# A change to a kernel

A Trainium2 kernel in Tile. Each change is traced through the code before it is run; then its result is given, and at the end why.

## The inputs

The reference program's inputs, by name, type and shape:

~~~text
L0_attn_x: float32 [4, 512, 1024]
L0_ffn_W_base: float32 [1024, 1024]
L0_ffn_b_base: float32 [1024]
L0_ffn_W_gate: float32 [8, 1024]
L0_ffn_A: float32 [8, 16, 1024]
L0_ffn_B: float32 [8, 1024, 16]
L1_attn_wq_a: float32 [256, 1024]
L1_attn_q_a_ln_w: float32 [256]
L1_attn_wq_b: float32 [4096, 256]
L1_attn_wkv_a: float32 [128, 1024]
L1_attn_kv_a_ln_w: float32 [64]
L1_attn_wkv_b: float32 [6144, 64]
L1_attn_wo: float32 [1024, 4096]
L1_ffn_W: float32 [1024, 1024]
L1_ffn_b: float32 [1024]
L1_ffn_A: float32 [8, 16, 1024]
L1_ffn_B: float32 [8, 1024, 16]
L1_ffn_router_W: float32 [8, 1024]
L1_ffn_router_b: float32 [8]
~~~

## The kernel

This version passes the check below. Parts that the changes do not touch are left out, as marked.

~~~python
import math
from contextlib import ExitStack
import concourse.bass as bass
import concourse.tile as tile
from concourse import mybir
from concourse.masks import make_causal_mask, make_identity
from concourse._compat import with_exitstack
F32 = mybir.dt.float32
FR = mybir.dt.float32r
AF = mybir.ActivationFunctionType
ALU = mybir.AluOpType
AX = mybir.AxisListType
PSUM = bass.MemoryType.PSUM
DRAM = bass.MemoryType.DRAM
P = 128
NB, S, D = 4, 512, 1024
NT = NB * S // P
TPB = S // P
ND = D // P
E, R = 8, 16
ER = E * R
H, NOPE, ROPE, VD, KVR, QR = 32, 64, 64, 128, 64, 256
HG = 8
NG = H // HG
HQ = 4
Q_START, Q_END = 34 + 144 + 1, S - 1
LORA_SCALE = 32 / 16
# ... lines 28 to 34 stand in the diff
KINDS = ("b11", "t1", "t2", "b22", "t3", "b21", "t4")
@with_exitstack
def block_kernel(ctx: ExitStack, tc: tile.TileContext, a: dict, out: bass.AP):
    nc = tc.nc
    V, A, G, T = nc.vector, nc.scalar, nc.gpsimd, nc.tensor
    const = ctx.enter_context(tc.tile_pool(name="const", bufs=1))
    small = ctx.enter_context(tc.tile_pool(name="small", bufs=3))
    dram = ctx.enter_context(tc.tile_pool(name="scratch", bufs=1, space=DRAM))
    xpool = tc.tile_pool(name="xres", bufs=1, side="right")
    xp = xpool.__enter__()
    x = xp.tile([P, NT, D], F32, name="x")
    x_in = a["x"].rearrange("(t p) d -> p t d", p=P)
    for j in range(TPB):
        for n in range(NB):
            t = n * TPB + j
            nc.sync.dma_start(out=x[:, t, :], in_=x_in[:, t, :])
    first = const.tile([P, 1], F32, name="first")
    V.memset(first, 1.0)
    A.activation(first, first, AF.Sqrt)
    epsilons = {}
    for eps in (1e-5, 1e-6):
        epsilons[eps] = const.tile([P, 1], F32, name=f"eps{len(epsilons)}")
        V.memset(epsilons[eps], eps)
    ident = const.tile([P, P], F32, name="ident")
    make_identity(nc, ident)
# ... lines 60 to 71 stand in the diff
        root = small.tile([P, n], F32, name="root")
        rooted[0] = A.activation(root, v, AF.Sqrt, bias=epsilons[eps])
        y = small.tile([P, n], F32, name="y")
        V.reciprocal(y, root)
        t = small.tile([P, n], F32, name="nt")
        V.scalar_tensor_tensor(out=t, in0=y, scalar=-0.5, in1=y, op0=ALU.mult, op1=ALU.mult)
        V.scalar_tensor_tensor(out=t, in0=v, scalar=eps, in1=t, op0=ALU.add, op1=ALU.mult)
        y2 = small.tile([P, n], F32, name=name, bufs=bufs)
        V.scalar_tensor_tensor(out=y2, in0=t, scalar=1.5, in1=y, op0=ALU.add, op1=ALU.mult)
        return y2
    def statistics(xs, tag="", bufs=3, junk=()):
        n = len(xs)
        mv = small.tile([P, n, 2], F32, name=f"mv{tag}", bufs=bufs)
        for k, xt in enumerate(xs):
            if k < len(junk):
                nm = small.tile([P, 1], F32, name="nm")
                A.activation(junk[k], xt, AF.Identity, scale=-1.0 / D, accum_out=nm)
                sq = small.tile([P, 1], F32, name="sq")
                A.activation(junk[k], xt, AF.Square, bias=nm, accum_out=sq)
                V.tensor_scalar(mv[:, k, 0:1], nm, -1.0, None, ALU.mult)
                V.tensor_scalar(mv[:, k, 1:2], sq, 1.0 / D, None, ALU.mult)
                continue
            st = small.tile([P, 2, 6], F32, name="st")
            for c in range(2):
                V.bn_stats(st[:, c, :], xt[:, c * 512 : (c + 1) * 512])
            V.bn_aggr(mv[:, k, :], st)
        return mv, rsqrt(mv[:, :, 1], n, 1e-5, f"rstd{tag}", bufs)
    def statistic(mv, xt, k):
        st = small.tile([P, 2, 6], F32, name="st")
        for c in range(2):
            V.bn_stats(st[:, c, :], xt[:, c * 512 : (c + 1) * 512])
        V.bn_aggr(mv[:, k, :], st)
    def normalise(dst, xt, mv, rstd, k, eng=None):
        return (eng or V).tensor_scalar(dst, xt, mv[:, k, 0:1], rstd[:, k : k + 1], ALU.subtract, ALU.mult)
    def split_psum(hi, lo, src):
        A.copy(hi, src)
        V.tensor_tensor(lo, src, f32(hi), ALU.subtract)
    def matmul3(ps, ah, al, bh, bl, start, stop, **kw):
        T.matmul(ps, lhsT=al, rhs=bh, start=start, stop=False, **kw)
        T.matmul(ps, lhsT=ah, rhs=bl, start=False, stop=False, **kw)
        T.matmul(ps, lhsT=ah, rhs=bh, start=False, stop=stop, **kw)
    def transposed(h, pools, ptp, sums=None):
        hp_, lp_ = pools
        hi = hp_.tile([P, ND, P], FR, name="hTh")
        lo = lp_.tile([P, ND, P], FR, name="hTl")
        for half in range(2):
            pt = ptp.tile([P, 4, P], F32, name="pt")
            for c in range(4):
                ch = half * 4 + c
                T.transpose(pt[:, c, :], h[:, ch * P : (ch + 1) * P], ident)
            part = slice(half * 4, half * 4 + 4)
            split_psum(hi[:, part, :], lo[:, part, :], pt)
            if sums is not None:
                dst, r0, r1 = sums
                V.tensor_reduce(dst[:, part, :], pt[:, :, r0:r1], AX.X, ALU.add)
        return hi, lo
    def broadcast_rows(pool, src, n, name):
        t = pool.tile([P, n], F32, name=name)
        nc.sync.dma_start(out=t, in_=src.partition_broadcast(P))
        return t
    def load_split(pool, stage, src, shape, name, eng=None):
        raw = stage.tile(shape, F32, name="stage")
        nc.sync.dma_start(out=raw, in_=src)
        hi = pool.tile(shape, FR, name=f"{name}_h")
        lo = pool.tile(shape, FR, name=f"{name}_l")
        A.copy(hi, raw)
        split = (eng or V).tensor_tensor(lo, raw, f32(hi), ALU.subtract)
        if eng is G:
            behind_split[0] = split
        return hi, lo
    behind_split = [None]
# ... lines 143 to 148 stand in the diff
        hTAp = aside.enter_context(tc.tile_pool(name="a_hTA", bufs=1))
        WAp = aside.enter_context(tc.tile_pool(name="a_WA", bufs=NQA))
        hTA = hTAp.tile([P, GA, S], F32, name="hTA")
        hTB = hTBp.tile([P, GB, S], F32, name="hTB")
# ... lines 153 to 245 stand in the diff
            with tc.tile_pool(name="b_st", bufs=bufs, side="right") as stage:
                for ch in chunks:
# ... lines 248 to 260 stand in the diff
                if k % 2 and k // 2 < NB:
                    statistic(mv, x[:, k // 2 * TPB, :], k // 2)
            stats0 = {0: (mv, rsqrt(mv[:, :, 1], NB, 1e-5, "rstd", 3))}
            aside.close()
            hp = wpools.enter_context(tc.tile_pool(name="b_h", bufs=2, side="right"))
            w0q = wpools.enter_context(tc.tile_pool(name="b_wB", bufs=1, side="right"))
            load_w0(w0q, range(ND // 2, ND), 3, (G, G))
            early = []
            for n in range(2):
                early.append(hp.tile([P, D], F32, name="h"))
                done = normalise(early[n], x[:, n * TPB, :], *stats0[0], n)
# ... lines 272 to 277 stand in the diff
        po = [pop.tile([P, 512], F32, name="po") for _ in cols[part]]
        for chunks in (range(ND),) if not in_halves else (range(ND // 2), range(ND // 2, ND)):
            for ps, (c0, c1) in zip(po, cols[part]):
                for ch in chunks:
                    wh, wl = w[ch]
                    matmul3(ps[:, 0 : c1 - c0], hh[:, ch, :], hl[:, ch, :], wh[:, c0:c1],
                            wl[:, c0:c1], start=(ch == 0), stop=(ch == ND - 1),
                            skip_group_check=in_halves)
        return po
    def weigh(po, rw, ptp, wk):
        hw = wk.tile([P, E, R], F32, name="hw")
        V.tensor_tensor(hw, po[0][:, 0:ER].rearrange("p (e r) -> p e r", e=E),
                        rw.unsqueeze(2).to_broadcast([P, E, R]), ALU.mult)
        pt = ptp.tile([P, 4, P], F32, name="pt")
        T.transpose(pt[:, 0, :], hw.rearrange("p e r -> p (e r)"), ident)
        hwh = wk.tile([P, P], FR, name="hwh")
        hwl = wk.tile([P, P], FR, name="hwl")
        split_psum(hwh, hwl, pt[:, 0, :])
        return hwh, hwl
    def finish(xt, po, hw, cols, bt, to=None):
        at = 0
        first = cols[-1][1] - D
        for s, (c0, c1) in enumerate(cols):
            skip = first if s == 0 else 0
            n = c1 - c0 - skip
            matmul3(po[s][:, skip : c1 - c0], hw[0], hw[1], bt[0][:, at : at + n],
                    bt[1][:, at : at + n], start=False, stop=True, skip_group_check=True)
            done = V.tensor_tensor(xt[:, at : at + n], xt[:, at : at + n],
                                   po[s][:, skip : c1 - c0], ALU.add)
            if to is not None:
                nc.sync.dma_start(out=to[:, at : at + n], in_=xt[:, at : at + n])
            at += n
        return done
    LAST = slice(2, 3)
    order = [n * TPB + j for j in range(TPB) for n in range(NB)]
    x_d = [[dram.tile([P, 512], F32, name=f"x_d{t}_{k}") for k in range(2)] for t in range(NT)]
    rawp = ctx.enter_context(tc.tile_pool(name="raw", bufs=1))
    NA = QR + KVR + ROPE
    wA = []
    def split_shared(pool, ch):
        r = rawA[:, ch * NA : (ch + 1) * NA]
        h, l = (pool.tile([P, NA], FR, name=f"wA{ch}{k}") for k in "hl")
        A.copy(h, r)
        G.tensor_tensor(l, r, f32(h), ALU.subtract)
        wA.append((h, l))
    whole = [(kind, s) for kind in KINDS for s in range(2)
             if kind[0] == "b" and (s or kind == "b11")]
    w1_d = {(kind, s): dram.tile([P, 2 - ((kind, s) in whole), ND // 2, W1B], F32,
                                 name=f"w1_{kind}{s}") for kind in KINDS for s in range(2)}
    def fetch_w1(room, u):
        c, s = divmod(u, 2)
        for k in range(2):
            nc.sync.dma_start(out=room[:, 2 * k * W1B : 2 * (k + 1) * W1B],
                              in_=a["w1"][c + k * ND // 2][:, 2 * s * W1B : 2 * (s + 1) * W1B])
    def prepare_w1(room, u):
        c, s = divmod(u, 2)
        b11, b12, b21, b22 = (room[:, k * W1B : (k + 1) * W1B] for k in range(4))
        for kind, to, a0, a1 in (("t1", b11, b12, b11), ("b22", b22, None, None),
# ... lines 336 to 339 left out
            if a0 is not None:
                V.tensor_tensor(to, a0, a1, ALU.subtract)
            n = 4 + 2 * (len(kept) % 3)
            kept.append((kind, s, c))
            h, l = (room[:, (n + k) * W1B : (n + k + 1) * W1B].bitcast(FR) for k in range(2))
            A.copy(h, to)
            G.tensor_tensor(l, to, f32(h), ALU.subtract)
# ... lines 347 to 355 left out
    stats1, hts1, c1 = {}, {}, ExitStack()
    order1 = order[:1] + [1, 2] + [t for t in order[1:] if t not in (1, 2, 3)]
    order1.insert(6, 3)
    def turn1(s, ptp):
        h = hp1.tile([P, D], F32, name="h")
        n, j = divmod(order1[s], TPB)
        normalise(h, x[:, order1[s], :], *stats1[j], n)
        return transposed(h, (hTh1, hTl1), ptp)
    with tc.tile_pool(name="b_hTh", bufs=2) as hTh, \
            tc.tile_pool(name="b_hTl", bufs=2) as hTl, tc.tile_pool(name="b_w", bufs=1) as bwp, \
            tc.tile_pool(name="b_work", bufs=2) as wk, \
            tc.tile_pool(name="b_pt", bufs=2, space=PSUM) as ptp, \
            tc.tile_pool(name="b_po", bufs=6, space=PSUM) as pop:
        with tc.tile_pool(name="b_stB", bufs=1) as stage:
            b0h, b0l = load_split(bwp, stage, a["b0T"], [P, D], "b0", G)
        bias0 = broadcast_rows(bwp, a["b0"], D, "bias0")
        def route(lg):
            def best(values):
                m = small.tile([P, 1], F32, name="best")
                V.tensor_reduce(m, values, AX.X, ALU.max)
                eq = wk.tile([P, E], F32, name="eq")
                V.scalar_tensor_tensor(out=eq, in0=values, scalar=m, in1=rank,
                                       op0=ALU.is_equal, op1=ALU.mult)
                k = small.tile([P, 1], F32, name="key")
                V.tensor_reduce(k, eq, AX.X, ALU.max)
                one = wk.tile([P, E], F32, name="one")
# ... lines 382 to 384 left out
            rest = wk.tile([P, E], F32, name="rest")
            V.scalar_tensor_tensor(out=rest, in0=one1, scalar=NEG, in1=lg, op0=ALU.mult, op1=ALU.add)
            m2, one2 = best(rest)
            e2 = small.tile([P, 1], F32, name="e2")
            V.tensor_tensor(e2, m2, m1, ALU.subtract)
            A.activation(e2, e2, AF.Exp)
            w1 = small.tile([P, 1], F32, name="w1")
            V.tensor_scalar(w1, e2, 1.0, None, ALU.add)
            V.reciprocal(w1, w1)
            w2 = small.tile([P, 1], F32, name="w2")
            V.tensor_tensor(w2, e2, w1, ALU.mult)
            rw = wk.tile([P, E], F32, name="rw")
            V.tensor_scalar(rw, one1, w1, None, ALU.mult)
            V.scalar_tensor_tensor(out=rw, in0=one2, scalar=w2, in1=rw, op0=ALU.mult, op1=ALU.add)
            return rw
        def routed(po):
            lg = wk.tile([P, E], F32, name="lg")
            V.tensor_copy(lg, po[0][:, ER : ER + E])
            return route(lg)
        def turn0(s):
# ... lines 405 to 407 left out
            else:
                h = hp.tile([P, D], F32, name="h")
                normalise(h, x[:, t, :], *stats0[s // NB], s % NB)
            return transposed(h, (hTh, hTl), ptp)
        hts = {0: turn0(0), 1: turn0(1)}
        po = {0: base(hts[0], w0, W0_COLS, pop, slice(0, 3), True)}
# ... lines 414 to 416 left out
        for s, t in enumerate(order):
            if s + 1 < NT:
                po[s + 1] = base(hts[s + 1], w0, W0_COLS, pop, slice(0, 1))
            q, k = divmod(s, NB)
            hw = weigh(po[s], routed(po[s]), ptp, wk) if s + 1 < NT else hw_last
            if s + 1 < NT:
                po[s + 1] += base(hts[s + 1], w0, W0_COLS, pop, slice(1, 2))
            for i in range(NB):
# ... lines 425 to 427 left out
                if 1 <= Q < TPB:
                    if i == 0:
                        mvs0[Q] = small.tile([P, NB, 2], F32, name="mv", bufs=3)
                    with tc.issue_after(done.ins):
                        statistic(mvs0[Q], x[:, i * TPB + Q, :], i)
                    if i == NB - 1:
                        stats0[Q] = mvs0[Q], rsqrt(mvs0[Q][:, :, 1], NB, 1e-5, "rstd", 3)
            if s + 2 < NT:
                hts[s + 2] = turn0(s + 2)
            if s == NT - 1:
                hts1[1] = turn1(1, ptp)
            with tc.issue_after(behind_split[0].ins):
                G.tensor_tensor(x[:, t, :], x[:, t, :], bias0, ALU.add)
            if s == NT - 2:
                hw_last = weigh(po[s + 1], routed(po[s + 1]), ptp, wk)
            if s + 1 < NT:
                po[s + 1] += base(hts[s + 1], w0, W0_COLS, pop, LAST)
            if s == NT - 2:
                wpools.close()
                hTh1 = c1.enter_context(tc.tile_pool(name="c1_hTh", bufs=2, side="right"))
                hTl1 = c1.enter_context(tc.tile_pool(name="c1_hTl", bufs=2, side="right"))
                hp1 = c1.enter_context(tc.tile_pool(name="c1_h", bufs=2, side="right"))
                hts1[0] = turn1(0, ptp)
# ... lines 451 to 453 left out
            if s in (10, 11, 12, 13):
                kind, half = whole[s - 10]
                row, col = int(kind[1]) - 1, int(kind[2]) - 1
                at = (2 * half + col) * W1B
                with tc.issue_after(kept_x.ins):
                    nc.sync.dma_start(out=w1_d[kind, half][:, 0],
# ... lines 460 to 480 left out
    slots = [ctx.enter_context(tc.tile_pool(name="slots", bufs=1))] * 2
# ... lines 482 to 489 left out
    G.memset(causal, 0.0)
    make_causal_mask(nc, causal[:, S - P : S], -NEG)
    def fetch_query(qd):
        hs = slice(qd * HQ, (qd + 1) * HQ)
# ... lines 494 to 500 left out
        G.memset(wk_, 0.0)
        for c in range(2):
            nc.sync.dma_start(out=pe[:, c], in_=a["wqpT"][:, c, hs, :])
        for k in range(2):
            rows = slice(k * NOPE, (k + 1) * NOPE)
            pair = slice(qd * HQ + k, (qd + 1) * HQ, 2)
            nc.sync.dma_start(out=wqn[rows], in_=a["wqn"][:, pair, :])
            nc.sync.dma_start(out=wk_[rows, :, k * KVR : (k + 1) * KVR], in_=a["wk"][:, pair, :])
        return pe, wqn, wk_
    def prepare_query(fetched, psp, name="po"):
# ... lines 511 to 514 left out
        G.tensor_tensor(wl[:, :, :, NOPE:P], pe, f32(wh[:, :, :, NOPE:P]), ALU.subtract)
        ps = psp.tile([P, 2, HQ, KVR], F32, name=name)
        for c in range(2):
            for i in range(0, HQ, 2):
                T.matmul(ps[:, c, i : i + 2, :], lhsT=wqn[:, i // 2, c * P : (c + 1) * P],
                         rhs=wk_[:, i // 2, :], start=True, stop=True)
        split_psum(wh[:, :, :, 0:NOPE], wl[:, :, :, 0:NOPE], ps)
# ... lines 522 to 537 left out
    NU = len(units)
    queries, probs, pTs, contexts, wouts = {}, {}, {}, {}, {}
    lo_, hi_, mid = slice(NOPE, NOPE + 32), slice(NOPE + 32, P), slice(NOPE, P)
    def query(u, psp, name):
# ... lines 542 to 544 left out
        ps = psp.tile([P, S], F32, name=name)
        for c in range(2):
            matmul3(ps, wh[:, c, i % HQ, :], wl[:, c, i % HQ, :], q[:, 0, c, :], q[:, 1, c, :],
                    start=(c == 0), stop=(c == 1))
        queries[u] = ps
    def rotate_query(u):
        ps = queries[u]
        f = qp.tile([P, S], F32, name="qf")
        A.copy(f, ps)
        t2 = qp.tile([P, S], F32, name="t2", bufs=1)
        V.tensor_tensor(t2[lo_], ps[hi_], ropeT[hi_, 1, :], ALU.mult)
        V.tensor_tensor(t2[hi_], ps[lo_], ropeT[lo_, 1, :], ALU.mult)
        G.tensor_tensor(f[mid], f[mid], ropeT[mid, 0, :], ALU.mult)
        G.tensor_tensor(f[mid], f[mid], t2[mid], ALU.add)
        queries[u] = f
    def split_query(u):
# ... lines 561 to 564 left out
        G.tensor_tensor(l, f[:, P:S], f32(h), ALU.subtract)
        queries[u] = f, h, l
    wqs, batches = {}, {}
    with tc.tile_pool(name="c1_w", bufs=1, side="right") as wap, \
            tc.tile_pool(name="c1_work", bufs=2) as wk, \
            tc.tile_pool(name="c1_pt", bufs=2, space=PSUM) as ptp, \
            tc.tile_pool(name="c1_pq", bufs=3, space=PSUM) as pqp, \
            tc.tile_pool(name="c1_pn", bufs=2, space=PSUM) as pnp, \
            tc.tile_pool(name="c1_pw", bufs=1, space=PSUM) as pwp:
        for ch in range(1, ND):
            split_shared(wap, ch)
        qlnw = wk.tile([P, 2], F32, name="qlnw", bufs=1)
        nc.sync.dma_start(out=qlnw, in_=a["q_ln"].rearrange("(c p) -> p c", p=P))
        V.tensor_scalar(qlnw, qlnw, -SM_SCALE, None, ALU.mult)
        kvlnw = wk.tile([P, KVR], F32, name="kvlnw", bufs=1)
        nc.sync.dma_start(out=kvlnw, in_=a["kv_ln"].partition_broadcast(P))
        ropeN = wk.tile([P, 2, TPB, ROPE], F32, name="ropeN", bufs=1)
        nc.sync.dma_start(out=ropeN, in_=a["ropeN"])
        def project(s, hts):
# ... lines 584 to 590 left out
            junk = wk.tile([P, QR], F32, name="junk")
            A.activation(junk, pq[:, 0:QR], AF.Square, scale=QR ** -0.5, accum_out=ss[:, 0:1])
            A.activation(junk[:, 0:KVR], pq[:, QR : QR + KVR], AF.Square, scale=KVR ** -0.5,
                         accum_out=ss[:, 1:2])
            rs = rsqrt(ss, 2, 1e-6)
            qn = wk.tile([P, QR], F32, name="qn")
            kf = wk.tile([P, P], F32, name="kf")
            A.mul(qn, pq[:, 0:QR], rs[:, 0:1])
            V.scalar_tensor_tensor(out=kf[:, 0:KVR], in0=pq[:, QR : QR + KVR],
                                   scalar=rs[:, 1:2], in1=kvlnw, op0=ALU.mult, op1=ALU.mult)
            pe = QR + KVR
            half = ROPE // 2
            t1 = wk.tile([P, ROPE], F32, name="kt1")
            V.tensor_tensor(t1, pq[:, pe : pe + ROPE], ropeN[:, 0, j, :], ALU.mult)
            t2 = wk.tile([P, ROPE], F32, name="kt2")
            V.tensor_tensor(t2[:, 0:half], pq[:, pe + half : pe + ROPE],
                            ropeN[:, 1, j, 0:half], ALU.mult)
            V.tensor_tensor(t2[:, half:ROPE], pq[:, pe : pe + half],
                            ropeN[:, 1, j, half:ROPE], ALU.mult)
            V.tensor_tensor(kf[:, KVR:P], t1, t2, ALU.add)
            return qn, kf
        def keep(s, qk):
            qn, kf = qk
            b, j = divmod(order1[s], TPB)
            at = slice(j * P, (j + 1) * P)
            nc.sync.dma_start(out=k_d[b][:, j, :], in_=kf[:, 0:KVR])
            pn = pnp.tile([P, 3, P], F32, name="pn")
            for c in range(2):
                T.transpose(pn[:, c, :], qn[:, c * P : (c + 1) * P], ident)
            T.transpose(pn[:, 2, :], kf, ident)
            qT = wk.tile([P, 2, 2, P], FR, name="qT")
            for c in range(2):
                w = qlnw[:, c : c + 1]
                A.mul(qT[:, 0, c, :], pn[:, c, :], w)
                V.scalar_tensor_tensor(out=qT[:, 1, c, :], in0=pn[:, c, :], scalar=w,
                                       in1=f32(qT[:, 0, c, :]), op0=ALU.mult, op1=ALU.subtract)
            nc.sync.dma_start(out=q_d[b][:, :, :, at], in_=f32(qT))
            kT = wk.tile([P, 2, P], FR, name="kT")
            split_psum(kT[:, 0, :], kT[:, 1, :], pn[:, 2, :])
            nc.sync.dma_start(out=kT_d[b][:, :, at], in_=f32(kT))
            if j == 0:
                kF = wk.tile([P, P], F32, name="kF")
# ... lines 633 to 635 left out
        stats1[TPB - 1] = statistics([x[:, t, :] for t in order[-NB:]], "c", 4)
        for s in range(NT + 1):
            if s < NT:
                qk[s] = project(s, hts[s])
            if s + 2 < NT:
                hts[s + 2] = turn1(s + 2, ptp)
# ... lines 642 to 654 left out
    c1.close()
    xpool.__exit__(None, None, None)
    slots.append(ctx.enter_context(tc.tile_pool(name="slotC", bufs=1, side="right")))
    with ExitStack() as c2:
        wup = c2.enter_context(tc.tile_pool(name="c2_wout", bufs=1, side="right"))
        cxp = c2.enter_context(tc.tile_pool(name="c2_cx", bufs=2, side="right"))
        xsp = c2.enter_context(tc.tile_pool(name="c2_x", bufs=5, side="right"))
        pso = c2.enter_context(tc.tile_pool(name="c2_pso", bufs=1, space=PSUM, side="right"))
# ... lines 663 to 666 left out
        rdd = heads.enter_context(tc.tile_pool(name="c2_rdd", bufs=4, space=DRAM))
        psq = heads.enter_context(tc.tile_pool(name="c2_psq", bufs=1, space=PSUM))
        pss = heads.enter_context(tc.tile_pool(name="c2_pss", bufs=2, space=PSUM))
        pst = heads.enter_context(tc.tile_pool(name="c2_pst", bufs=2, space=PSUM))
        psv = heads.enter_context(tc.tile_pool(name="c2_psv", bufs=1, space=PSUM))
        OF = {3: 0, 2: 512, 1: 896, 0: 1152}
# ... lines 673 to 675 left out
        for t in turned_in:
            G.memset(t, 0.0)
        divided = {}
        def divisors(u, rs2):
# ... lines 680 to 684 left out
            for k in range(P // 32):
                at = slice(k * 32, (k + 1) * 32)
# ... lines 687 to 693 left out
        def scores(u):
# ... lines 695 to 703 left out
            for i in range(TPB - 1, -1, -1):
                n = (i + 1) * P
                ps = pss.tile([P, S], F32, name="pss")
                if i == 0:
                    T.matmul(ps[:, 0:n], lhsT=f[:, 0:P], rhs=kF, start=True, stop=True)
                else:
                    at = slice((i - 1) * P, i * P)
                    matmul3(ps[:, 0:n], h[:, at], l[:, at], kT[:, 0, 0:n], kT[:, 1, 0:n],
                            start=True, stop=True)
                to = p[:, OF[i] : OF[i] + n]
                turn_of[0] = V.tensor_tensor_reduce(out=to, in0=ps[:, 0:n], in1=causal[:, S - n : S], scale=1.0,
                                                    scalar=-NEG, op0=ALU.add, op1=ALU.min,
                                                    accum_out=mn[:, i : i + 1])
                A.activation(to, to, AF.Exp, bias=mn[:, i : i + 1], scale=-1.0,
# ... lines 718 to 725 left out
        def turn(u):
            p = probs.pop(u)
            pTs[u] = pT = tp.tile([P, 1280], F32, name="pT")
            for copy, js in ((A.copy, (0,)), (A.copy, (3, 1)), (V.tensor_copy, (2,))):
                ps = pst.tile([P, S], F32, name="pst")
                w = 0
                for j in js:
                    for i in range(j, TPB):
                        T.transpose(ps[:, w : w + P], p[:, OF[i] + j * P : OF[i] + (j + 1) * P], ident)
                        w += P
                copy(pT[:, AT[js[0]] : AT[js[0]] + w], ps[:, 0:w])
                yield
        def context(u):
# ... lines 739 to 742 left out
            ps = psv.tile([P, S], F32, name="psv")
            for j in range(TPB):
                w = S - j * P
                for n in range(2):
                    T.matmul(ps[n * KVR : (n + 1) * KVR, S - w : S], lhsT=k[:, j, :],
                             rhs=pTs[u + n][:, AT[j] : AT[j] + w], start=(j == 0),
                             stop=(j == TPB - 1))
            V.tensor_tensor(contexts[g, b][:, i // 2, :], ps, divided.pop(u), ALU.mult)
            del pTs[u], pTs[u + 1]
            yield
        def operands(parts, add, split):
            for part in parts:
                a11 = part(0, 0)
                yield split(a11)
                a12, a21, a22 = part(0, 1), part(1, 0), part(1, 1)
                s1 = add("s1", a21, a22, ALU.add)
                yield split(s1)
                s2 = add("s2", s1, a11, ALU.subtract)
                yield split(s2)
                s4 = add("s4", a12, s2, ALU.subtract)
                yield split(s4)
                yield split(add("s1", a11, a21, ALU.subtract))
                yield split(a12)
                yield split(a22)
        def adder(pool, width):
            def add(name, a0, a1, op):
# ... lines 769 to 771 left out
            return add
        def splitter(pool, width, name):
            def split(src):
                h = pool.tile([P, width, P], FR, name=f"{name}h", bufs=3)
                l = pool.tile([P, width, P], FR, name=f"{name}l", bufs=3)
                A.copy(h, src)
                G.tensor_tensor(l, src, f32(h), ALU.subtract)
# ... lines 779 to 786 left out
        def project(g, b):
# ... lines 788 to 791 left out
            for j in range(0, TPB, 2):
                at, xs, banks = {}, {}, {}
                for t, k in ((0, 0), (1, 1), (0, 1), (1, 0)):
                    at[t, k] = x_d[b * TPB + j + t][k]
                    xs[t, k] = xsp.tile([P, 512], F32, name="xs")
                    nc.sync.dma_start(out=xs[t, k], in_=at[t, k])
                for kind, bank, start, to, last in STEPS:
# ... lines 799 to 802 left out
                    with tc.issue_after(turn_of[0].ins):
                        if (more := next(outs, None)) is not None:
                            parts.append(more)
                    for c, (wh, wl) in enumerate(w[kind]):
                        matmul3(banks[bank], h[:, c, :], l[:, c, :], wh, wl,
                                start=start and c == 0, stop=c == HG // 4 - 1,
                                skip_group_check=True)
                        if c + 1 < HG // 4:
                            yield
                    turn_of[0] = V.tensor_tensor(xs[to], xs[to], banks[bank], ALU.add)
                    if last and (g, b) == (NG - 1, 0):
                        V.bn_stats(stats_d[j + to[0]][:, to[1], :], xs[to])
                    if last:
                        nc.sync.dma_start(out=at[to], in_=xs[to])
                    yield
        def fetch_output(g, pr):
            room = slot(2)
            wo = [room[:, k * D : (k + 1) * D] for k in range(2)]
            for k in range(2):
                nc.sync.dma_start(out=wo[k], in_=a["woT"][g * HG + 2 * pr + k])
            wv = room[:, 2 * D : 2 * D + 2 * KVR].rearrange("p (k d) -> p k d", k=2)
            nc.sync.dma_start(out=wv, in_=a["wv"][:, g * HG + 2 * pr : g * HG + 2 * pr + 2, :])
            return wo, wv
        def prepare_output(g, fetched):
# ... lines 827 to 830 left out
            def block(n, half, at):
# ... lines 832 to 834 left out
                for k in range(2):
                    T.matmul(po[at][k * KVR : (k + 1) * KVR, :], lhsT=wv[:, k, :],
                             rhs=wo[k][:, half * 512 : half * 512 + 512], start=True, stop=True)
                if half and n + 1 < len(prs):
                    fetched = fetch_output(g, prs[n + 1])
            def src(at):
                return po[at] if at in po else room[:, at, :]
            def kept(to, at):
                A.copy(room[:, to, :], po[at])
            def high(kind, at):
                n = len(wouts[g].setdefault(kind, []))
                h, l = (wup.tile([P, 512], FR, name=f"{kind}{n}{k}") for k in "hl")
                A.copy(h, src(at))
                wouts[g][kind].append((h, l))
            def low(kind, at):
                h, l = wouts[g][kind][-1]
                with tc.issue_after(turn_of[0].ins):
                    V.tensor_tensor(l, src(at), f32(h), ALU.subtract)
            def less(to, a0, a1):
                with tc.issue_after(turn_of[0].ins):
                    V.tensor_tensor(src(to), src(a0), src(a1), ALU.subtract)
# ... lines 856 to 949 left out
        def split_w1(kind, s, cs, eng):
            w = w1[kind, s]
            for c in cs:
                A.copy(w[:, 0, c], f32(w)[:, 1, c])
                eng.tensor_tensor(w[:, 1, c], f32(w)[:, 1, c], f32(w)[:, 0, c], ALU.subtract)
# ... lines 955 to 960 left out
        for u in range(NU + 3):
# ... lines 962 to 970 left out
            sc = scores(u) if u < NU else iter(())
            tn = turn(u - 1) if 0 < u <= NU else iter(())
            if u >= 3 and u % 2:
                cx = context(u - 3)
            advance(sc)
            advance(sc)
# ... lines 977 to 980 left out
            advance(sc)
            advance(sc)
# ... lines 983 to 997 left out
            if u < NU:
# ... lines 999 to 1006 left out
                if (g, b) == (NG - 1, NB - 1) and i == 1:
                    late = raw()
                    hs = {0: [late[:, (t + 1) * D : (t + 2) * D] for t in range(2)]}
                    load_x(0, hs[0])
                    nc.sync.dma_start(out=late[:, 0:D], in_=a["b1T"])
                if (g, b) == (NG - 1, NB - 1) and i in (4, 5):
                    load_w1("t" + "12"[i - 4], 0, (0, 2)[i - 4])
        heads.close()
        attn.close()
        advance(filler, 3)
        dp = ctx.enter_context(ExitStack())
        dp.enter_context(tc.manual_schedule(engines={e.engine for e in (T, V, A, G)}))
        w1p += [dp.enter_context(tc.tile_pool(name="d_w0", bufs=1))]
        abp = dp.enter_context(tc.tile_pool(name="d_a", bufs=1))
        splits = dp.enter_context(tc.tile_pool(name="d_split", bufs=3))
        ptp = dp.enter_context(tc.tile_pool(name="d_pt", bufs=2, space=PSUM))
        NP = NT // 2
        blocks, sums, roots, offs = {}, {}, {}, {}
        def fetch_h(q):
            hs[q] = [hp.tile([P, D], F32, name=f"h{t}") for t in range(2)]
            load_x(q, hs[q])
        def fetch_x(q, ts=range(2)):
            if 0 in ts:
                xo[q] = [xop.tile([P, D], F32, name=f"xo{t}") if q % 2 else
                         late[:, (t + 1) * D : (t + 2) * D] for t in range(2)]
            load_x(q, xo[q], ts)
        def root(mv, n):
            r = small.tile([P, n], F32, name="root")
            A.activation(r, mv[:, :, 1], AF.Sqrt, bias=epsilons[1e-5])
            return mv, r
        def scales(mv, r, n, tiles):
            v = mv[:, :, 1]
# ... lines 1039 to 1041 left out
            V.scalar_tensor_tensor(out=t, in0=y, scalar=-0.5, in1=y, op0=ALU.mult, op1=ALU.mult)
            V.scalar_tensor_tensor(out=t, in0=v, scalar=1e-5, in1=t, op0=ALU.add, op1=ALU.mult)
            y2 = small.tile([P, n], F32, name="y2d")
            V.scalar_tensor_tensor(out=y2, in0=t, scalar=1.5, in1=y, op0=ALU.add, op1=ALU.mult)
            off = small.tile([P, n], F32, name="off")
            V.scalar_tensor_tensor(out=off, in0=mv[:, :, 0], scalar=-1.0, in1=y2, op0=ALU.mult,
                                   op1=ALU.mult)
            for k, s in enumerate(tiles):
# ... lines 1050 to 1054 left out
        def turn1(q, half):
            for t in range(2):
                j = (2 * q + t) % TPB
                pt = ptp.tile([P, 4, P], F32, name="pt")
                for c in range(4):
                    ch = half * 4 + c
                    T.transpose(pt[:, c, :], hs[q][t][:, ch * P : (ch + 1) * P], ident)
                blocks[t, half] = abp.tile([P, ND // 2, P], F32, name=f"a{t}{half}")
                A.copy(blocks[t, half], pt)
                r0, r1 = max(Q_START - j * P, 0), min(Q_END - j * P, P)
                if r0 < r1:
                    if half == 0:
                        sums[j] = small.tile([P, ND, 1], F32, name=f"sum{j}")
                    V.tensor_reduce(sums[j][:, half * 4 : half * 4 + 4, :], pt[:, :, r0:r1], AX.X,
                                    ALU.add)
        def pair_sums(k):
            name, a0, a1, op = (("s1", (1, 0), (1, 1), ALU.add), ("s2", "s1", (0, 0), ALU.subtract),
                                ("s4", (0, 1), "s2", ALU.subtract),
                                ("s3", (0, 0), (1, 0), ALU.subtract))[k]
# ... lines 1074 to 1086 left out
        at, xs, banks = {}, {}, {}
        def fetch_last(j):
            for t, k in ((0, 0), (1, 1), (0, 1), (1, 0)):
                at[j + t, k] = x_d[(NB - 1) * TPB + j + t][k]
                xs[j + t, k] = xsp.tile([P, 512], F32, name="xs")
                nc.sync.dma_start(out=xs[j + t, k], in_=at[j + t, k])
        fetch_last(0)
        load_w1("b11", 0)
        mv = small.tile([P, TPB, 2], F32, name="mv")
        for s in range(TPB):
            V.bn_aggr(mv[:, s, :], stats_d[s])
        for n in range(14):
# ... lines 1099 to 1101 left out
            if n < 12:
                queue.append(next(outs))
            if start:
                banks[bank] = pso.tile([P, 512], F32, name=f"po{bank}")
            for c, (wh, wl) in enumerate(w[kind]):
                matmul3(banks[bank], h[:, c, :], l[:, c, :], wh, wl, start=start and c == 0,
                        stop=c == HG // 4 - 1, skip_group_check=True)
            if n == 0:
                mv, r = root(mv, TPB)
            to = xs[j + t, k]
# ... lines 1112 to 1138 left out
    hp = dp.enter_context(tc.tile_pool(name="d_h", bufs=1))
    w1r = dp.enter_context(tc.tile_pool(name="d_c", bufs=1, side="right"))
    xop = dp.enter_context(tc.tile_pool(name="d_x", bufs=1, side="right"))
    wk = dp.enter_context(tc.tile_pool(name="d_work", bufs=2, side="right"))
    acc = dp.enter_context(tc.tile_pool(name="d_acc", bufs=1, space=PSUM))
    lop = dp.enter_context(tc.tile_pool(name="d_lo", bufs=2, space=PSUM))
# ... lines 1145 to 1157 left out
    def mixture(sums):
# ... lines 1159 to 1162 left out
        part = wk.tile([P, E, ND], F32, name="part")
# ... lines 1164 to 1167 left out
        pr = ptp.tile([P, 4, P], F32, name="pt")
# ... lines 1169 to 1173 left out
        V.tensor_reduce(nmx, lg, AX.X, ALU.max, negate=True)
        ex = small.tile([P, E], F32, name="ex1")
        den = small.tile([P, 1], F32, name="den1")
        A.activation(ex, lg, AF.Exp, bias=nmx, accum_out=den)
        yield
        rden = small.tile([P, 1], F32, name="rden1")
# ... lines 1180 to 1185 left out
    def lora(q, t):
        for k in range(2):
            at = slice(k * 512, (k + 1) * 512)
            ps = lop.tile([P, 512], F32, name="lo")
# ... lines 1190 to 1193 left out
    def weighed(q, t):
# ... lines 1195 to 1198 left out
        pt = ptp.tile([P, 4, P], F32, name="pt")
# ... lines 1200 to 1209 left out
        at = slice(k * D // 4, (k + 1) * D // 4)
        G.tensor_tensor(xo[q][t][:, at], xo[q][t][:, at], bias1[:, at], ALU.add)
    def product(q, step, s, h, l):
        kind, bank, start, (t, half), _ = STEPS[step]
# ... lines 1214 to 1216 left out
        ps, w = banks[s, bank], w1[kind, s]
# ... lines 1218 to 1221 left out
        at = (2 * s + half) * W1B - (ER if s or half else 0)
        if (s, half) == (0, 1):
            at, skip = W1B, ER
            to = inputs[q][:, t, :]
# ... lines 1226 to 1229 left out
        to = xo[q][t][:, at : at + W1B - skip]
        V.tensor_tensor(to, to, ps[:, skip:W1B], ALU.add)
    def last_out(q, s):
        at = slice(0, 2 * W1B - ER) if s == 0 else slice(2 * W1B - ER, D)
# ... lines 1234 to 1246 left out
    mix, at_work = None, {}
# ... lines 1248 to 1250 left out
    for q in range(NP):
# ... lines 1252 to 1255 left out
        for step in range(7):
# ... lines 1257 to 1279 left out
            if more and q + 1 >= TPB // 2:
                if step == 1:
                    mv = small.tile([P, 2, 2], F32, name="mvd")
# ... lines 1283 to 1287 left out
                if step == 2:
                    mv, r = root(mv, 2)
# ... lines 1290 to 1331 left out
            if not odd and step == 6:
                mix = mixture(sums)
# ... lines 1334 to 1354 left out
def _laid_out(i):
    import numpy as np
    even_odd = np.concatenate([np.arange(0, ROPE, 2), np.arange(1, ROPE, 2)])
    half = ROPE // 2
# ... lines 1359 to 1405 left out
~~~

## The check

Each version is built for the chip and then run in the instruction-level simulator with its race detector on. The run must end, and the outputs must be finite and agree with the reference within bounds. A version can fail by a data race, a semaphore race, a deadlock, NaN or inf, wrong values, a read of memory that it has not written, or a refusal by the build. The simulator fills memory that was never written with NaN and refuses most reads of bytes that still belong to an earlier tile. Tile gives a tile its slot at its first write; tiles of one tag take their slots in the order in which the code first writes them, while other ready work may be reordered; a deadlock over slots is found when the kernel is built.

## Change 1, to the kernel above

~~~diff
--- before.py
+++ after.py
@@ -28,7 +28,7 @@
 MSCALE = 0.1 * 1.0 * math.log(128.0) + 1.0
 SM_SCALE = (NOPE + ROPE) ** (-0.5) * MSCALE * MSCALE
 NEG = -1.0e30
-GW = 32
+GW, GL = 32, 16
 NGR = D // GW
 W0_COLS = ((0, 392), (392, 776), (776, 1160))
 W1B = (ER + D) // 4
@@ -60,12 +60,14 @@
     rank = const.tile([P, E], F32, name="rank")
     for e in range(E):
         G.memset(rank[:, e : e + 1], float(E - e))
-    same_col = const.tile([P, GW], F32, name="same_col")
-    V.tensor_copy(same_col, ident[:, 0:GW])
-    for n in range(1, NB):
-        V.tensor_tensor(same_col, same_col, ident[:, n * GW : (n + 1) * GW], ALU.add)
+    same_col = const.tile([P, GL], F32, name="same_col")
+    V.tensor_reduce(same_col, ident.rearrange("p (k l) -> p l k", l=GL), AX.X, ALU.add)
+    same_half = const.tile([P, 2], F32, name="same_half")
+    V.tensor_reduce(same_half, ident.rearrange("p (b k) -> p b k", b=2), AX.X, ALU.add)
     same_n = const.tile([P, NB], F32, name="same_n")
-    V.tensor_reduce(same_n, ident.rearrange("p (n l) -> p n l", n=NB), AX.X, ALU.add)
+    each_n = const.tile([P, 2 * NB], F32, name="each_n")
+    V.tensor_reduce(each_n, ident.rearrange("p (k l) -> p k l", l=GL), AX.X, ALU.add)
+    V.tensor_reduce(same_n, each_n.rearrange("p (b n) -> p n b", b=2), AX.X, ALU.add)
     def f32(t):
         return t.bitcast(F32)
     def rsqrt(v, n, eps, name="y2", bufs=3):
@@ -143,6 +145,7 @@
     rooted = [None]
     GA, GB = 20, 12
     NQA, NQ = GA // 4, NGR // 4
+    GBK = 8
     wpools, aside = ExitStack(), ExitStack()
     with tc.tile_pool(name="a_hTB", bufs=1) as hTBp, tc.tile_pool(name="a_WB", bufs=GB // 4) as WBp, \
             tc.tile_pool(name="a_work", bufs=2) as wk:
@@ -153,93 +156,103 @@
         def hT(g):
             return hTA[:, g, :] if g < GA else hTB[:, g - GA, :]
         exps = []
-        def weights(gram, eng):
-            masked = wk.tile([P, 4 * NB, GW], F32, name="masked")
-            V.tensor_tensor(masked, gram.rearrange("p g (n l) -> p (g n) l", n=NB),
-                            same_col.unsqueeze(1).to_broadcast([P, 4 * NB, GW]), ALU.mult)
-            sc = wk.tile([P, 4, NB], F32, name="sc")
+        def weights(gram):
+            n = GBK * NB
+            masked = wk.tile([P, n, GL], F32, name="masked")
+            V.tensor_tensor(masked, gram.rearrange("p g (m l) -> p (g m) l", m=NB),
+                            same_col.unsqueeze(1).to_broadcast([P, n, GL]), ALU.mult)
+            sc = wk.tile([P, GBK, NB], F32, name="sc")
             V.tensor_reduce(sc.rearrange("p g n -> p (g n)"), masked, AX.X, ALU.add)
-            top = small.tile([P, 4, 1], F32, name="top")
+            top = small.tile([P, GBK, 1], F32, name="top")
             V.tensor_reduce(top, sc, AX.X, ALU.max)
-            ex = wk.tile([P, 4, NB], F32, name="ex")
-            V.tensor_tensor(ex, sc, top.to_broadcast([P, 4, NB]), ALU.subtract)
+            ex = wk.tile([P, GBK, NB], F32, name="ex")
+            V.tensor_tensor(ex, sc, top.to_broadcast([P, GBK, NB]), ALU.subtract)
             exps.append(A.activation(ex, ex, AF.Exp, scale=1.0 / math.sqrt(S)))
-            den = small.tile([P, 4, 1], F32, name="den")
+            den = small.tile([P, GBK, 1], F32, name="den")
             V.tensor_reduce(den, ex, AX.X, ALU.add)
-            rden = small.tile([P, 4, 1], F32, name="rden")
+            rden = small.tile([P, GBK, 1], F32, name="rden")
             V.reciprocal(rden, den)
-            pr = wk.tile([P, 4, NB], F32, name="pr")
-            V.tensor_tensor(pr, ex, rden.to_broadcast([P, 4, NB]), ALU.mult)
-            V.tensor_tensor(pr, pr, same_n.unsqueeze(1).to_broadcast([P, 4, NB]), ALU.add)
-            wt = wk.tile([P, 4 * NB, GW], F32, name="wt", bufs=3)
+            pr = wk.tile([P, GBK, NB], F32, name="pr")
+            V.tensor_tensor(pr, ex, rden.to_broadcast([P, GBK, NB]), ALU.mult)
+            V.tensor_tensor(pr, pr, same_n.unsqueeze(1).to_broadcast([P, GBK, NB]), ALU.add)
+            halves = wk.tile([P, GBK, 2, NB], F32, name="halves")
+            V.tensor_tensor(halves, pr.unsqueeze(2).to_broadcast([P, GBK, 2, NB]),
+                            same_half.unsqueeze(1).unsqueeze(3).to_broadcast([P, GBK, 2, NB]),
+                            ALU.mult)
+            return halves
+        def turned(halves, k, psp, Wp, eng):
+            wt = wk.tile([P, 8 * NB, GL], F32, name="wt", bufs=3)
             eng.tensor_tensor(
-                wt, pr.rearrange("p g n -> p (g n)").unsqueeze(2).to_broadcast([P, 4 * NB, GW]),
-                same_col.unsqueeze(1).to_broadcast([P, 4 * NB, GW]), ALU.mult)
-            return wt.rearrange("p (g n) l -> p g (n l)", g=4)
-        def turned(wt, ps, Wp):
+                wt, halves[:, 4 * k : 4 * k + 4].rearrange("p g b m -> p (g b m)").unsqueeze(2)
+                .to_broadcast([P, 8 * NB, GL]),
+                same_col.unsqueeze(1).to_broadcast([P, 8 * NB, GL]), ALU.mult)
+            wt = wt.rearrange("p (g k) l -> p g (k l)", g=4)
+            ps = psp.tile([P, 4, P], F32, name="ps")
             for g in range(4):
                 T.transpose(ps[:, g, :], wt[:, g, :], ident)
             w = Wp.tile([P, 4, P], F32, name="w")
             A.copy(w, ps)
             return w
-        xv = x.rearrange("p (n j) (g l) -> p j g n l", n=NB, l=GW)
+        xv = x.rearrange("p (n j) (k l) -> p j k n l", n=NB, l=GL)
         def mix(q, w, j, psp):
             ps = psp.tile([P, 4, P], F32, name="ps")
             for g in range(4):
                 T.matmul(ps[:, g, :], lhsT=hT(4 * q + g)[:, j * P : (j + 1) * P], rhs=w[:, g, :],
                          start=True, stop=True)
-            xs = xv[:, j, 4 * q : 4 * q + 4]
-            V.tensor_tensor(xs, xs, ps.rearrange("p g (n l) -> p g n l", n=NB), ALU.add)
+            xs = xv[:, j, 8 * q : 8 * q + 8]
+            V.tensor_tensor(xs, xs, ps.rearrange("p g c -> p (g c)")
+                            .rearrange("p (k n l) -> p k n l", n=NB, l=GL), ALU.add)
         psA, psB = ExitStack(), ExitStack()
-        with tc.tile_pool(name="a_hB", bufs=1) as hBp, tc.tile_pool(name="a_hA", bufs=2) as hAp:
-            gAp = psA.enter_context(tc.tile_pool(name="a_gA", bufs=1, space=PSUM))
-            hB = [hBp.tile([P, GB, P], F32, name=f"hB{j}") for j in range(TPB)]
-            junk = hBp.tile([P, D], F32, name="junk")
-            gA = [gAp.tile([P, 4, P], F32, name=f"gA{q}") for q in range(NQA)]
-            with tc.tile_pool(name="a_pt", bufs=NQ - NQA, space=PSUM, side="right") as ptp:
+        with tc.tile_pool(name="a_h", bufs=2) as hp:
+            junkp = psB.enter_context(tc.tile_pool(name="a_junk", bufs=1, side="right"))
+            junk = junkp.tile([P, D], F32, name="junk")
+            gp = psA.enter_context(tc.tile_pool(name="a_g", bufs=1, space=PSUM))
+            grams = [gp.tile([P, GBK, 2 * GW], F32, name=f"g{k}") for k in range(NGR // GBK)]
+            with tc.tile_pool(name="a_pt", bufs=4, space=PSUM, side="right") as ptp:
                 for j in range(TPB):
-                    hA = hAp.tile([P, GA, P], F32, name="hA")
+                    h = hp.tile([P, NGR, P], F32, name="h")
                     xs = [x[:, n * TPB + j, :] for n in range(NB)]
                     sets = (xs[:3], xs[3:]) if j == 0 else (xs,)
                     norms = []
                     with tc.issue_after((normed if j == 1 else rooted[0]).ins) if j else ExitStack():
                         for k, part in enumerate(sets):
-                            mv, rstd = statistics(part, "", 3,
-                                                  [junk] * (k == 0) * (1 + (j > 1)))
+                            mv, rstd = statistics(part, "", 3, [junk] * (k == 0) * (1 + (j > 1)))
                             norms += [(mv, rstd, i) for i in range(len(part))]
                             if j == 0 and k == 0:
                                 off = small.tile([P, 3], F32, name="off")
                                 V.scalar_tensor_tensor(out=off, in0=mv[:, :, 0], scalar=-1.0,
                                                        in1=rstd, op0=ALU.mult, op1=ALU.mult)
-                    for dst, c0, c1 in ((hA, 0, GA * GW), (hB[j], GA * GW, D)):
+                    hv = h.rearrange("p g c -> p (g c)").rearrange("p (k n l) -> p n k l", n=NB, l=GL)
+                    for c in range(0, D, 512) if j == 0 else (0,):
+                        at = slice(c, c + (512 if j == 0 else D))
                         for n, (mv, rstd, i) in enumerate(norms):
-                            to = dst.rearrange("p g (n l) -> p n g l", n=NB)[:, n]
-                            xt = xs[n][:, c0:c1].rearrange("p (g l) -> p g l", l=GW)
-                            if j == 0 and c0 == 0 and n < 3:
+                            to = hv[:, n, at.start // GL : at.stop // GL]
+                            xt = xs[n][:, at].rearrange("p (k l) -> p k l", l=GL)
+                            if j == 0 and n < (2 if c else 3):
                                 normed = A.activation(to, xt, AF.Identity, bias=off[:, i : i + 1],
                                                       scale=rstd[:, i : i + 1])
                             else:
-                                normalise(to, xt, mv, rstd, i, G if c0 and n < 2 else V)
-                    for q in range(NQ):
+                                normalise(to, xt, mv, rstd, i)
+                    def turn(q):
                         pt = ptp.tile([P, 4, P], F32, name="pt")
                         for g in range(4 * q, 4 * q + 4):
-                            src = hA[:, g, :] if g < GA else hB[j][:, g - GA, :]
-                            T.transpose(pt[:, g % 4, :], src, ident)
+                            T.transpose(pt[:, g % 4, :], h[:, g, :], ident)
                         dst = hTA[:, 4 * q : 4 * q + 4] if q < NQA else hTB[:, 4 * q - GA : 4 * q - GA + 4]
                         A.copy(dst[:, :, j * P : (j + 1) * P], pt)
-                    for g in range(GA):
-                        T.matmul(gA[g // 4][:, g % 4, :], lhsT=hA[:, g, :], rhs=hA[:, g, :],
-                                 start=(j == 0 and g % 4 == 0), stop=(j == TPB - 1),
-                                 skip_group_check=True)
-            gBp = psB.enter_context(tc.tile_pool(name="a_gB", bufs=1, space=PSUM, side="right"))
-            gB = [gBp.tile([P, 4, P], F32, name=f"gB{q}") for q in range(NQ - NQA)]
-            for q in range(NQ - NQA):
-                for g in range(4):
-                    for j in range(TPB):
-                        T.matmul(gB[q][:, g, :], lhsT=hB[j][:, 4 * q + g, :],
-                                 rhs=hB[j][:, 4 * q + g, :], start=(j == 0 and g == 0),
-                                 stop=(j == TPB - 1), skip_group_check=True)
-            ws = [turned(weights(g, (G, V)[q % 2]), g, WAp) for q, g in enumerate(gA)]
+                    def gram(q):
+                        for g in range(4 * q, 4 * q + 4):
+                            for b in range(2):
+                                half = slice(b * 2 * GW, (b + 1) * 2 * GW)
+                                T.matmul(grams[g // GBK][half, g % GBK, :], lhsT=h[:, g, half],
+                                         rhs=h[:, g, half], start=(j == 0 and g % GBK == 0),
+                                         stop=(j == TPB - 1), skip_group_check=True)
+                    for q in range(NQ):
+                        if j < TPB - 1:
+                            turn(q)
+                        gram(q)
+                    if j == TPB - 1:
+                        for q in range(NQ):
+                            turn(q)
         w0p = wpools.enter_context(tc.tile_pool(name="b_wA", bufs=1, side="right"))
         w0 = []
         def load_w0(pool, chunks, bufs, engines):
@@ -248,13 +261,18 @@
                     w0.append(load_split(pool, stage, a["w0"][ch], [P, W0_COLS[-1][1]], f"w0{ch}",
                                          engines[ch % 2]))
         load_w0(w0p, range(ND // 2), 2, (G, G))
-        psA.close()
         with tc.tile_pool(name="a_ps", bufs=4, space=PSUM) as psp:
-            ws += [turned(weights(g, (V, G)[q % 2]), g, WBp) for q, g in enumerate(gB)]
+            ws = []
+            for k, gram in enumerate(grams):
+                halves = weights(gram)
+                for i in range(2):
+                    q = 2 * k + i
+                    ws.append(turned(halves, i, psp, WAp if q < NQA else WBp, (V, G)[i]))
+                    if q > 0:
+                        mix(q - 1, ws[q - 1], 0, psp)
+            mix(NQ - 1, ws[NQ - 1], 0, psp)
             with tc.issue_after(exps[-1].ins):
                 A.activation(first, first, AF.Sqrt)
-            for q in range(NQ):
-                mix(q, ws[q], 0, psp)
             mv = small.tile([P, NB, 2], F32, name="mv", bufs=3)
             for k, (q, j) in enumerate((q, j) for q in range(NQA) for j in range(1, TPB)):
                 mix(q, ws[q], j, psp)
@@ -272,6 +290,7 @@
             for j in range(1, TPB):
                 for q in range(NQA, NQ):
                     mix(q, ws[q], j, psp)
+        psA.close()
         psB.close()
     def base(hts, w, cols, pop, part, in_halves=False):
         hh, hl = hts
~~~

### Trace

1. The diff, hunk by hunk.
- `GL = 16` is added.
- `same_col` becomes [P,16]. `same_half` [P,2] and `each_n` [P,8] are new. `same_n` is rebuilt from `each_n`.
- `GBK = 8` is added.
- `weights` works on [P,8,64] grams and returns `halves`. `turned` builds `wt`, takes a `ps` slot and copies into `w`. `mix` uses a (k n l) view with l=16.
- Pools: `a_hB` and `a_hA` go. `a_h` (bufs=2, 16 KiB tiles), `a_junk` (right side, held by `psB`) and `a_g` (four PSUM tiles) come. `a_pt` has 4 bufs.
- Gram matmuls are issued per 64-column half. `gB` is gone.
- `psA.close()` moves to the end, beside `psB.close()`. The first mix round interleaves with `turned`.

2. Do the masks match the new layout? A row of a group is p = 64b + 16n + l. `same_col` sums ident over k with l innermost, giving 1 where p%16 = l. `each_n[p,k]` is 1 where p//16 = k = 4b+n, and the view "p (b n) -> p n b" reduced over b gives n. `same_half` gives p//64. For p=0 these give l=0, n=0, b=0. For p=70: l=6, n=0, b=1. For p=127: l=15, n=3, b=1. All are written in full before use, so this closes.

3. Do the gram values agree? `hv` has 64 k blocks of (n,l), so group g holds k=2g and 2g+1. `h[:, g, half]` with b=1 is columns 64..127 and lands in partitions 64..127 of `grams[g//8][half, g%8, :]`. Row (n,l) against column (m,l'), masked by l'=l, gives `sc[p,g,m]`. `halves` places the weight in its own half and `wt` is [P,(g b m),l], 4×2×4×16 = 512. Transposed, w[p,c] = wt[c,p], which is block diagonal in b. `mix` adds ps column 64k+16n+l to `xv[:, j, 8q+k, n, l]`: q=0 gives k 0..7, q=4 gives 32..39, q=7 gives 56..63. Values agree.

4. Does `start` erase a neighbour's sum? Each gram tile is 8·64·4 = 2048 bytes, one bank. At j=0, g=0, b=0 starts on partitions 0..63 and b=1 on 64..127. The Trainium skill's PSUM page says a start clears the bank only on the quadrants written, so the second leaves quadrants 0 and 1 alone. Groups g=1..7 find clear bits, overwrite and set; j=1..3 accumulate. The same holds at g=8, 16 and 24 in the other banks. Closed by `start=(j == 0 and g % GBK == 0)`.

5. Do the PSUM banks fit? `a_g` takes 4 and `a_pt` 4, total 8. Later `a_g` 4 and `a_ps` 4, again 8. `psA.close()` follows the exit of `a_ps`. It fits exactly.

6. Can slots deadlock? `ps` is filled by `turned(q)`, drained by `A.copy`, then filled by `mix(q-1)` and drained by V. First trip: q=0 has no mix. Middle trip: q=4, then mix 3. Last trip: q=7, then mix 6, then mix 7. `w` needs 5 slots for q=0..4 and 3 for q=5..7; WAp has 5, and WBp has GB//4 = 3. `wt` has three and each is released by its transposes. At j=3 all grams precede the turns, and `pt` drains through `A.copy`. No cycle is visible.

7. Are the normalised bytes complete? At j=0, c=0: n=0,1,2 on A and n=3 on V, k 0..31. At c=512: n=0,1 on A, n=2,3 on V, k 32..63. j=1..3 cover all 64 blocks on V. `off` has three columns for i=0..2. `normed` is set before j=1. Every byte of `h` is written before its reads.

8. Operand legality. V takes one PSUM tensor in `masked` and in `mix`. G in `turned` reads only SBUF `halves` and `same_col`. Patterns have at most three free dimensions. Matmul N=64, M=64 at partition 64 is a legal column position. This closes.

9. Does SBUF fit while `load_w0(w0p, ...)` runs? Open at that time, in bytes per partition:
- `x` 65536
- hTA 40960, hTB 24576
- WA 5·2048 = 10240, WB 6144
- `b_wA` 4·2·1160·4 = 37120
- `b_st` 2·4640 = 9280
- `a_work`: masked 4096, wt 6144, sc, ex and pr 768, halves 512, together 11520
- `a_junk` 4096, since `psB` closes only later

These sum to 209472. Printed `const` tiles, padded to 32: 96+512+32+64+96 = 800, giving 210272.

10. What remains of the limit? The Trainium skill's SBUF page gives about 208 KiB usable, which leaves about 2,600 for `small`. Printed tags with three 32-byte slots: root, y, nt, y2, mv, rstd, nm, sq, off, top, den, rden, best, key, e2, w1, w2, y2d, sum1..3, ex1, den1, rden1, mvd, which is 25·96 = 2400. `st` is 192, and mvc and rstdc are 128 each. The total is 2848, already over, with unseen tags such as those for `ss` and `mn` still to come. The old version had `junk` in `a_hB`, closed by then, and a smaller `a_work`, so it stood nearly 5 KiB lower. This suspicion does not close. It assumes that `small` reserves all its tags at once and that the limit is exact.

11. Does the release order hold? On the right side the order of opening is `xres`, `a_junk`, `b_wA`, `b_h`, `b_wB`. `psB.close()` releases `a_junk` while the three pools above stay open until `wpools.close()`. Every other printed release on a side is last-in first-out: `xpool.__exit__` waits for `c1.close()`, and `aside.close()` comes off the top of the left side. Earlier, `psB` held only the sole right-side PSUM pool. A side kept as a stack would refuse this release or misplace the space. The same line is thus the weak point twice.

12. Weighing: arithmetic, banks, flags and slot order all close. The pool `a_junk`, held on the right side under the weight pools, exceeds the counted space by a little and breaks the nesting. Either would be met at build, before any run. The forecast is a build refusal, tempered by the narrow margin and by the unprinted rule for releases.

Verdict before the run: the build refuses it (chance of passing: 41 in 100).

### Result

The version was refused by the build.

~~~text
ValueError: Not enough space for pool "b_st" with 9.0625 kb per partition, max_allocated=0 in MemoryType.SB. There was 7.875 kb per partition left
  Pool allocated at kernel.py:259
  line 1422, in kernel: block_kernel(tc, args, out)
~~~

## Trying a fix

Steps 9 and 10 found it: `b_st` needs 9.0625 KiB, 7.875 are left, so 1216 bytes are missing while `psB` still holds the 4096-byte `a_junk`. Its last use is inside the `a_h` block, so closing it there suffices and also removes step 11's nesting doubt.

~~~diff
--- before.py
+++ after.py
@@ -204,6 +204,6 @@
                             .rearrange("p (k n l) -> p k n l", n=NB, l=GL), ALU.add)
         psA, psB = ExitStack(), ExitStack()
-        with tc.tile_pool(name="a_h", bufs=2) as hp:
-            junkp = psB.enter_context(tc.tile_pool(name="a_junk", bufs=1, side="right"))
+        with tc.tile_pool(name="a_h", bufs=2) as hp, \
+                tc.tile_pool(name="a_junk", bufs=1, side="right") as junkp:
             junk = junkp.tile([P, D], F32, name="junk")
             gp = psA.enter_context(tc.tile_pool(name="a_g", bufs=1, space=PSUM))
~~~

The first `load_w0` gains 4096 bytes against 1216 missing, so 2880 remain. For the second, `aside` frees 51200 while `b_h`, `b_wB` and a three-slot `b_st` take 59232, which leaves 4128 by the same count. `psB` becomes empty and its close does nothing. The weight tiles may reuse the bytes of `junk`, and Tile makes them wait for its last use. The main risk is a fault of the new gram layout that the build refusal hid. Chance of passing: 85 in 100.

The patched version passed the check.

The run confirms that the first `load_w0` fits, that the second, forecast to leave 4128 bytes, fits too, and that no fault of the new gram layout was hidden behind the refusal. The version was not run on a chip. The patch cures the fault and keeps the whole change but the late release of `junk`, whose bytes the weight tiles may now reuse after its last use. No other printed place needs it.

## Why change 1 failed

A pool fits only in what the pools open at its own opening leave; the message shows that rule. Before the change `junk` lay in `a_hB`, which closed before `load_w0`. `a_work` was also smaller then, 10624 bytes against 11520: `sc`, `ex` and `pr` have since doubled, +384, and `halves` is new, +512. Together 4096 + 896 bytes more were free, enough to cover the shortfall.

On a chip. The build refuses this version, so no program exists and nothing reaches a chip.

The trace in hindsight. Steps 9 and 10 decided it: the open pools sum to 209472 bytes with `b_st`, the printed `const` tiles add 800 and the printed `small` tags 2848, which recounts to 213120, about 300 over a limit of about 212,800. If `small` holds all its tags at once, the left-out lines hold about 900 bytes more. Step 10 flagged its reliance on unseen tags and on an exact limit, and the refusal agrees with it. Step 11's question, whether `psB.close()` may release `a_junk` under three open right-side pools, stays open: the build refused the space for `b_st`, and the patched version no longer has that arrangement. Step 12 named that nesting as a second cause, which no run tested.

To carry over. When a scratch tile moves from a pool that closes early to one held by a later-closing stack, sum in bytes every pool open at each pool opening before that stack closes, including the growth of work tiles in the same change.
